# A change to a kernel

A Trainium2 kernel in Tile for eight cores. Each change is traced through the code before it is run; then its result is given, and at the end why.

## The inputs

From the reference program:

~~~python
kernel_name = 'mk_recurrent_d1_jaxref_r8_e9e358'
_drawn_inputs = setup_float32
def setup_float32(seed: int=0):
    np.random.seed(seed)
    _w = jnp.asarray
    def _L0_attn_setup():
        import jax, jax.numpy as jnp
        import numpy as np
        D_MODEL = 128
        NUM_HEADS = 16
        HEAD_DIM = D_MODEL // NUM_HEADS
        WINDOW = 128
        SCALE = HEAD_DIM ** (-0.5)
        key = jax.random.key(0)
        ks = jax.random.split(key, 5)
        B, S = (2, 256)
        x = jax.random.normal(ks[0], (B, S, D_MODEL), dtype=jnp.float32)
        init = lambda k: jax.random.normal(k, (D_MODEL, D_MODEL), dtype=jnp.float32) * D_MODEL ** (-0.5)
        return {'x': x, 'Wq': init(ks[1]), 'Wk': init(ks[2]), 'Wv': init(ks[3]), 'Wo': init(ks[4])}
    _L0_attn_in = _L0_attn_setup()
    def _L0_ffn_setup():
        import jax, jax.numpy as jnp
        import numpy as np
        E, D, F = (8, 128, 512)
        B, S = (4, 256)
        def _layernorm(x, g, b, eps=1e-05):
            mu = jnp.mean(x, axis=-1, keepdims=True)
            var = jnp.var(x, axis=-1, keepdims=True)
            return (x - mu) * jax.lax.rsqrt(var + eps) * g + b
        key = jax.random.key(0)
        ks = jax.random.split(key, 5)
        return {'input_features': jax.random.normal(ks[0], (B, S, D), jnp.float32), 'centroids': jax.random.normal(ks[1], (E, D), jnp.float32) * 0.1, 'ln_g': jnp.ones((E, D), jnp.float32), 'ln_b': jnp.zeros((E, D), jnp.float32), 'w1': jax.random.normal(ks[2], (E, F, D), jnp.float32) * (1.0 / np.sqrt(D).astype(np.float32)), 'b1': jnp.zeros((E, F), jnp.float32), 'w2': jax.random.normal(ks[3], (E, D, F), jnp.float32) * (1.0 / np.sqrt(F).astype(np.float32)), 'b2': jnp.zeros((E, D), jnp.float32)}
    _L0_ffn_in = _L0_ffn_setup()
    _d = {'L0_attn_x': _L0_attn_in['x'], 'L0_attn_Wq': _L0_attn_in['Wq'], 'L0_attn_Wk': _L0_attn_in['Wk'], 'L0_attn_Wv': _L0_attn_in['Wv'], 'L0_attn_Wo': _L0_attn_in['Wo'], 'L0_ffn_centroids': _L0_ffn_in['centroids'], 'L0_ffn_ln_g': _L0_ffn_in['ln_g'], 'L0_ffn_ln_b': _L0_ffn_in['ln_b'], 'L0_ffn_w1': _L0_ffn_in['w1'], 'L0_ffn_b1': _L0_ffn_in['b1'], 'L0_ffn_w2': _L0_ffn_in['w2'], 'L0_ffn_b2': _L0_ffn_in['b2']}
    _x0 = _d['L0_attn_x']
    _d['L0_attn_x'] = jax.random.normal(jax.random.fold_in(jax.random.key(0), 1), (4, 512, 128), dtype=_x0.dtype)
    del _x0
    return _d
def setup_float32(seed=0):
    import zlib
    import numpy as np
    out = dict(_drawn_inputs(seed))
    spreads = {'L0_ffn_ln_g': (1.0, 0.6),
     'L0_ffn_ln_b': (0.0, 0.8),
     'L0_ffn_b1': (0.0, 0.8),
     'L0_ffn_b2': (0.0, 0.8)}
    factors = {}
    for name, (base, spread) in spreads.items():
        noise = np.random.default_rng([zlib.crc32(name.encode()), seed]).standard_normal(out[name].shape)
        drawn = base * np.exp(spread * noise) if base else spread * noise
        out[name] = jnp.asarray(drawn.astype(out[name].dtype))
    for name, factor in factors.items():
        out[name] = (out[name] * factor).astype(out[name].dtype)
    return out
def setup_inputs():
    return {k: jnp.asarray(v).astype(jnp.bfloat16) for k, v in setup_float32(0).items()}
~~~

## The kernel

This version passes the check below.

~~~python
import numpy as np
import ml_dtypes
import concourse.bass as bass
from concourse import mybir
from concourse.libnrt import PhysicalAddress, logical_to_physical_core_id
from concourse.replica_groups import get_dma_mask_from_physical
from concourse.kernels.custom_comms.mesh import tile_mesh_allgather_device
BF = mybir.dt.bfloat16
F32 = mybir.dt.float32
U32 = mybir.dt.uint32
I32 = mybir.dt.int32
ALU = mybir.AluOpType
ACTF = mybir.ActivationFunctionType
AX = mybir.AxisListType
EPS = 1e-5
SCALE = 8.0 ** -0.5
BIG = 1e30
CAP = 64
SAFE = 64.0
GROUPS = [list(range(8))]
def input_shard_spec():
    all8 = ("core_a", "core_b", "hbm")
    return {
        "L0_attn_x": (("core_a", "core_b"), None, None),
        "L0_ffn_ln_g": (all8, None),
        "L0_ffn_ln_b": (all8, None),
        "L0_ffn_w1": (all8, None, None),
        "L0_ffn_b1": (all8, None),
        "L0_ffn_w2": (all8, None, None),
    }
def kernel(tc, ins, outs):
    nc = tc.nc
    x = ins["L0_attn_x"]
    out = outs[0]
    eye = np.eye(128, dtype=np.float32)
    k_np = np.zeros((128, 476), np.float32)
    k_np[:, 0:128] = eye
    k_np[:, 128:256] = eye[::-1]
    for p in range(128):
        k_np[p, 256 + (p // 8) % 4] = 1.0
    k_np[:, 260:268] = np.arange(8)
    k_np[:, 268:284] = np.tile(256 * np.arange(8), 2)
    k_np[:, 332:460] = np.triu(np.ones((128, 128)))
    for p in range(128):
        k_np[p, 460 + p // 8] = 1.0
    s_row = (256 * np.arange(8)[:, None] + np.arange(1, CAP + 1)[None, :]).reshape(1, 512)
    s_np = np.zeros((128, 644), np.float32)
    s_np[:, 0:512] = s_row
    s_np[:, 512:516] = s_row.reshape(4, 128).T
    s_np[:, 516:644] = eye
    c_s = nc.inline_tensor(s_np.astype(np.float16), name="c_slots")
    c_k = nc.inline_tensor(k_np.astype(ml_dtypes.bfloat16), name="c_const")
    nc.scalar.preload_act_table_set("natural_log_exp_and_others")
    with (
        tc.tile_pool(name="sb", bufs=1) as sb,
        tc.tile_pool(name="wp", bufs=10) as wkp,
        tc.tile_pool(name="wh", bufs=4) as wkh,
        tc.psum_pool(name="ps", bufs=1) as ps,
    ):
        def pair(tag, shape, dt, name):
            return ps.tile(shape, dt, name=name, tag=tag)
        def bank(tag, shape, dt, name):
            return ps.tile(shape, dt, name=name, tag=tag)
        x4 = sb.tile([128, 4, 128], BF, name="x4")
        nc.sync.dma_start(out=x4[:], in_=x[0].rearrange("(k p) d -> p k d", p=128))
        cid = sb.tile([128, 476], BF, name="cid")
        nc.scalar.dma_start(out=cid[:], in_=c_k[:, :])
        ident = cid[:, 0:128]
        base = cid[:, 268:284]
        tri = cid[:, 332:460]
        heads = cid[:, 460:476]
        wnat = sb.tile([128, 4, 128], BF, name="wnat")
        nc.sync.dma_start(out=wnat[:, 1, :], in_=ins["L0_attn_Wk"][:, :])
        nc.scalar.dma_start(out=wnat[:, 0, :], in_=ins["L0_attn_Wq"][:, :])
        w1n = sb.tile([128, 4, 128], BF, name="w1n")
        nc.sync.dma_start(out=w1n[:].rearrange("p c d -> p (c d)"), in_=ins["L0_ffn_w1"][0].rearrange("(p c) d -> p (c d)", c=4))
        w2n = sb.tile([128, 512], BF, name="w2n")
        nc.scalar.dma_start(out=w2n[:], in_=ins["L0_ffn_w2"][0])
        nc.sync.dma_start(out=wnat[:, 2, :], in_=ins["L0_attn_Wv"][:, :])
        nc.sync.dma_start(out=wnat[:, 3, :], in_=ins["L0_attn_Wo"][:, :])
        F16 = mybir.dt.float16
        kc = sb.tile([128, 644], F16, name="kc")
        nc.sync.dma_start(out=kc[:], in_=c_s[:, :])
        keys = kc[:, 0:512]
        gb = sb.tile([128, 2], BF, name="gb")
        nc.gpsimd.dma_start(out=gb[:, 0:1], in_=ins["L0_ffn_ln_g"][0].rearrange("(p o) -> p o", o=1))
        nc.gpsimd.dma_start(out=gb[:, 1:2], in_=ins["L0_ffn_ln_b"][0].rearrange("(p o) -> p o", o=1))
        b1r = sb.tile([128, 512], BF, name="b1r")
        nc.vector.memset(b1r[:], 0.0)
        nc.gpsimd.dma_start(out=b1r[0:1, :], in_=ins["L0_ffn_b1"][:, :])
        cent = sb.tile([128, 128], BF, name="cent")
        nc.vector.memset(cent[:], 0.0)
        nc.gpsimd.dma_start(out=cent[0:8, :], in_=ins["L0_ffn_centroids"][:, :])
        b2n = sb.tile([128, 128], BF, name="b2n")
        nc.vector.memset(b2n[:], 0.0)
        nc.gpsimd.dma_start(out=b2n[0:8, :], in_=ins["L0_ffn_b2"][:, :])
        E = mybir.EngineType
        order = tc.manual_schedule(engines={E.PE, E.Activation, E.DVE, E.Pool})
        order.__enter__()
        zeros = sb.tile([128, 512], BF, name="zeros")
        nc.vector.memset(zeros[:], 0.0)
        warm = bank("y", [128, 512], F32, "warm")
        for i in range(7):
            nc.tensor.matmul(warm[:], lhsT=zeros[:, 0:128], rhs=zeros[:], start=True, stop=True, skip_group_check=True)
        vh = nc.vector.partition_id() % 2
        sh = nc.sync.partition_id() % 2
        xe = sb.tile([128, 256], BF, name="xe")
        nc.sync.dma_start(out=xe[0:64, :], in_=x[0][bass.ds(sh * 384, 128), :].rearrange("(p t) d -> p (t d)", t=2))
        nc.sync.dma_start(out=xe[64:128, :], in_=x[0][bass.ds(sh * 128 + 128, 128), :].rearrange("(p t) d -> p (t d)", t=2))
        ones = sb.tile([128, 128], BF, name="ones")
        nc.vector.memset(ones[:], 1.0)
        on128 = sb.tile([128, 128], BF, name="on128")
        nc.vector.memset(on128[:], 1.0 / 128.0)
        vaug = sb.tile([128, 3, 16, 9], BF, name="vaug")
        nc.vector.memset(vaug[:, :, :, 8:9], 1.0)
        every = sb.tile([128, 7, 256], BF, name="every")
        nc.vector.memset(every[:], 0.0)
        xa = x4[:, bass.ds(vh * 3, 1), :].rearrange("p o d -> p (o d)")
        xb_ = x4[:, bass.ds(vh + 1, 1), :].rearrange("p o d -> p (o d)")
        xc = x4[:, bass.ds(2 - vh, 1), :].rearrange("p o d -> p (o d)")
        xs = [xa, xb_, xc]
        st = sb.tile([128, 3, 6], F32, name="st")
        mv = sb.tile([128, 3, 2], F32, name="mv")
        vv = sb.tile([128, 5], F32, name="vv")
        rr = sb.tile([128, 5], F32, name="rr")
        half = sb.tile([128, 1], F32, name="half")
        nc.vector.memset(half[:], -0.5)
        z = sb.tile([128, 3, 128], BF, name="z")
        zr = sb.tile([128, 384], BF, name="zr")
        zw = pair("c", [128, 1024], F32, "zw")
        zps = zw[:, 0:512].bitcast(BF)
        wf = zw[:, 512:1024]
        wt = sb.tile([128, 3, 128], BF, name="wt")
        aps = pair("b", [128, 2048], BF, "aps")
        cf = sb.tile([128, 12], F32, name="cf")
        ij = sb.tile([128, 128], BF, name="ij")
        kT = sb.tile([128, 384], BF, name="kT")
        qb = sb.tile([128, 256], BF, name="qb")
        qm = sb.tile([128, 4, 256], BF, name="qm")
        w1t = sb.tile([128, 512], BF, name="w1t")
        wsend1 = sb.tile([128, 512], BF, name="wsend1")
        wsend2 = sb.tile([128, 512], BF, name="wsend2")
        def normal(b, r):
            nc.vector.tensor_scalar(out=z[:, b, :], in0=xs[b], scalar1=mv[:, b, 0:1], scalar2=rr[:, r:r + 1], op0=ALU.subtract, op1=ALU.mult)
        gbf = sb.tile([128, 2], F32, name="gbf")
        nc.gpsimd.tensor_copy(gbf[:], gb[:])
        gn = sb.tile([128, 1], F32, name="gn")
        nc.gpsimd.tensor_scalar(out=gn[:], in0=gbf[:, 1:2], scalar1=gbf[:, 0:1], scalar2=1.0 / 128.0, op0=ALU.subtract, op1=ALU.mult)
        mone = sb.tile([128, 256], BF, name="mone")
        nc.gpsimd.affine_select(out=mone[:, 128:256], in_=ones[:], pattern=[[1, 128]], base=0, channel_multiplier=-1, compare_op=ALU.is_ge, fill=0.0)
        nc.gpsimd.affine_select(out=mone[:, 0:128], in_=ones[:], pattern=[[-1, 128]], base=0, channel_multiplier=1, compare_op=ALU.is_ge, fill=0.0)
        wgt = sb.tile([128, 2, 128], BF, name="wgt")
        nc.gpsimd.memset(wgt[:], 0.0)
        fold = sb.tile([128, 128], BF, name="fold")
        nc.gpsimd.tensor_scalar(out=fold[:], in0=ident, scalar1=gbf[:, 0:1], scalar2=gn[:], op0=ALU.mult, op1=ALU.add)
        for i in range(2):
            nc.tensor.transpose(aps[:, i * 128:(i + 1) * 128], wnat[:, i, :], ident)
        wps = pair("a", [128, 2048], BF, "wps")
        for c in range(4):
            nc.tensor.transpose(wps[:, c * 128:(c + 1) * 128], w1n[:, c, :], ident)
        for b in range(2):
            nc.vector.bn_stats(st[:, b, :], xs[b])
        for b in range(2):
            nc.vector.bn_aggr(mv[:, b, :], st[:, b, :])
        nc.vector.tensor_scalar_add(vv[:, 0:2], mv[:, 0:2, 1], EPS)
        nc.vector.tensor_scalar(out=vv[:, 2:4], in0=mv[:, 0:2, 1], scalar1=1.0 + EPS, scalar2=EPS + EPS * EPS, op0=ALU.mult, op1=ALU.add)
        nc.scalar.activation(rr[:, 0:4], vv[:, 0:4], ACTF.Ln)
        nc.scalar.activation(rr[:, 0:4], rr[:, 0:4], ACTF.Exp, scale=-0.5)
        nc.scalar.preload_act_table_set("exp_and_others")
        nc.vector.tensor_copy(ij[:], cid[:, bass.ds(vh * 128, 128)])
        nc.vector.tensor_copy(cf[:], cid[:, 256:268])
        normal(0, 0)
        normal(1, 1)
        for b in range(2):
            nc.tensor.transpose(zps[:, b * 128:(b + 1) * 128], z[:, b, :], ij[:])
        nc.vector.tensor_copy(wt[:, 0:2, :].rearrange("p a b -> p (a b)"), aps[:, 0:256])
        nc.vector.bn_stats(st[:, 2, :], xs[2])
        for b in range(2):
            nc.tensor.transpose(aps[:, 512 + b * 128:640 + b * 128], z[:, b, :], ident)
        nc.tensor.transpose(aps[:, 768:896], cent[:], ident)
        nc.tensor.transpose(aps[:, 256:384], wnat[:, 2, :], ident)
        w2v = w2n[:].rearrange("d (p c) -> d c p", c=4)
        nc.vector.tensor_copy(zr[:, 0:256], zps[:, 0:256])
        nc.vector.bn_aggr(mv[:, 2, :], st[:, 2, :])
        zn = sb.tile([128, 256], BF, name="zn")
        nc.vector.tensor_copy(zn[:], aps[:, 512:768])
        nc.vector.tensor_scalar_add(vv[:, 4:5], mv[:, 2, 1:2], EPS)
        nc.gpsimd.tensor_tensor(out=rr[:, 4:5], in0=vv[:, 4:5], in1=half[:], op=ALU.pow)
        rat = sb.tile([128, 2], F32, name="rat")
        nc.gpsimd.tensor_tensor(out=rat[:], in0=vv[:, 0:2], in1=rr[:, 0:2], op=ALU.mult)
        nc.gpsimd.tensor_tensor(out=rat[:], in0=rat[:], in1=rr[:, 2:4], op=ALU.mult)
        centT = sb.tile([128, 8], BF, name="centT")
        nc.vector.tensor_copy(centT[:], aps[:, 768:776])
        qps = bank("o", [128, 512], F32, "qps")
        kps = bank("y", [128, 512], F32, "kps")
        nc.tensor.matmul(qps[:, 0:256], lhsT=wt[:, 0, :], rhs=zr[:, 0:256], start=True, stop=True)
        nc.tensor.matmul(kps[:, 0:256], lhsT=wt[:, 1, :], rhs=zr[:, 0:256], start=True, stop=True)
        nc.scalar.copy(w1t[:], wps[:, 0:512])
        nc.vector.tensor_scalar(out=qm[:, 0, :], in0=qps[:, 0:256], scalar1=cf[:, 0:1], scalar2=None, op0=ALU.mult)
        nc.scalar.copy(kT[:, 0:256], kps[:, 0:256])
        nc.tensor.matmul(wf, lhsT=fold[:], rhs=w1t[:], start=True, stop=False)
        nc.tensor.matmul(wf.rearrange("d (c p) -> d c p", c=4), lhsT=on128[:], rhs=b1r[:].rearrange("o (p c) -> o c p", c=4), start=False, stop=True)
        nc.scalar.copy(wsend1[:], wf)
        nc.vector.tensor_copy(qb[:], qps[:, 0:256])
        normal(2, 4)
        wot = sb.tile([128, 128], BF, name="wot")
        sqk = sb.tile([128, 384], BF, name="sqk")
        sqq = sb.tile([128, 256], BF, name="sqq")
        def qmask(m):
            nc.vector.tensor_scalar(out=qm[:, m, :], in0=qb[:], scalar1=cf[:, m:m + 1], scalar2=None, op0=ALU.mult)
        def squares_k():
            nc.vector.tensor_tensor(out=sqk[:], in0=kT[:], in1=kT[:], op=ALU.mult)
        wall1 = sb.tile([128, 8, 512], BF, name="wall1")
        wall2 = sb.tile([128, 8, 512], BF, name="wall2")
        coll = tc.collective(replica_groups=GROUPS, shared_outs=[wall1[:], wall2[:]], sems=2)
        cw = coll.__enter__()
        def send1():
            return cw.remote_dma_broadcast_einops(wall1[:], wsend1[:], remote_sem=cw.sems[0], repeat="R p f -> S p R f")
        def send2(i1):
            i2 = cw.remote_dma_broadcast_einops(wall2[:], wsend2[:], remote_sem=cw.sems[1], repeat="R p f -> S p R f")
            cw.wait_inc(cw.sems[0], i1, acquire=[wall1[:]])
            cw.wait_inc(cw.sems[1], i2, acquire=[wall2[:]])
            coll.__exit__(None, None, None)
        opened = []
        def pv(P, gi, c0, kb, qb, h):
            nc.tensor.matmul(ops[:, qb * 144 + h * 9:qb * 144 + h * 9 + 9], lhsT=P[:, gi, c0:c0 + 128], rhs=vaug[:, kb, h, :],
                             start=not opened, stop=False, skip_group_check=True)
            opened.append(1)
        def keep_ge(ap, sign, n):
            nc.gpsimd.affine_select(out=ap, in_=ap, pattern=[[0, n], [-sign, 128]], base=0, channel_multiplier=sign,
                                    compare_op=ALU.is_ge, fill=0.0)
        def less_max(S, gi, c0, qb, h, nm):
            nc.tensor.matmul(S[:, gi, c0:c0 + 128], lhsT=nm[:, qb, h:h + 1].to_broadcast([128, 128]), rhs=ident, start=False, stop=True, skip_group_check=True)
        class Unit:
            def __init__(self, kind, gp, m=None):
                self.kind, self.gp, self.m = kind, gp, m
                self.heads = (lambda gi, mm: 4 * (2 * gp + gi) + mm)
            def mm(self, tag, nm=None):
                S = self.S = pair(tag, [128, 2, 512], F32, "S")
                gp, m = self.gp, self.m
                kw = dict(stop=(nm is None), skip_group_check=True)
                if self.kind == "ab":
                    for kb in range(2):
                        for gi in range(2):
                            r = slice(32 * (2 * gp + gi), 32 * (2 * gp + gi) + 32)
                            nc.tensor.matmul(S[:, gi, kb * 256:kb * 256 + 256], lhsT=kT[r, kb * 128:kb * 128 + 128], rhs=qm[r, m, :], start=True, **kw)
                            for qb_ in range(2 if nm is not None else 0):
                                less_max(S, gi, kb * 256 + qb_ * 128, qb_, self.heads(gi, m), nm)
                else:
                    for m in range(4):
                        for gi in range(2):
                            r = slice(32 * (2 * gp + gi), 32 * (2 * gp + gi) + 32)
                            nc.tensor.matmul(S[:, gi, m * 128:m * 128 + 128], lhsT=kT[r, 256:384], rhs=qm[r, m, 128:256], start=True, **kw)
                            if nm is not None:
                                less_max(S, gi, m * 128, 1, self.heads(gi, m), nm)
            def exp(self):
                self.P = wkp.tile([128, 2, 512], BF, name="P")
                nc.scalar.activation(self.P[:], self.S[:], ACTF.Exp, scale=SCALE)
            def mask(self, dve=False):
                P = self.P
                if dve:
                    nc.vector.tensor_tensor(out=P[:, :, 128:384], in0=P[:, :, 128:384], in1=mone[:].unsqueeze(1).to_broadcast([128, 2, 256]), op=ALU.mult)
                    return
                if self.kind == "ab":
                    keep_ge(P[:, :, 128:256], 1, 2)
                    keep_ge(P[:, :, 256:384], -1, 2)
                else:
                    keep_ge(P[:].rearrange("p g (m q) -> p (g m) q", m=4), -1, 8)
            def pv(self):
                P = self.P
                for gi in range(2):
                    if self.kind == "ab":
                        h = self.heads(gi, self.m)
                        pv(P, gi, 0, 0, 0, h)
                        pv(P, gi, 384, 1, 1, h)
                        pv(P, gi, 128, 0, 1, h)
                        pv(P, gi, 256, 1, 0, h)
                    else:
                        for m in range(4):
                            pv(P, gi, m * 128, 2, 1, self.heads(gi, m))
            def all(self, tag, nm):
                self.mm(tag, nm)
                self.exp()
                self.mask()
                self.pv()
        bad = sb.tile([128, 4], F32, name="bad")
        bmax = sb.tile([1, 2], F32, name="bmax")
        badb = sb.tile([128, 2], F32, name="badb")
        flag = sb.tile([1, 1], I32, name="flag")
        def squares_q():
            nc.vector.tensor_tensor(out=sqq[:], in0=qb[:], in1=qb[:], op=ALU.mult)
        def bound_mm(aff):
            for i, src in enumerate([sqk[:, 0:128], sqk[:, 128:256], sqk[:, 256:384], sqq[:, 0:128], sqq[:, 128:256]]):
                nc.tensor.matmul(aff[:, 16 * i:16 + 16 * i], lhsT=src, rhs=heads, start=True, stop=True, skip_group_check=True)
        def bound(aff):
            nc.vector.tensor_reduce(out=bad[:, 0:1], in_=aff[:, 0:48], op=ALU.max, axis=AX.X)
            nc.vector.tensor_reduce(out=bad[:, 1:2], in_=aff[:, 48:80], op=ALU.max, axis=AX.X)
        def overflow():
            nc.vector.scalar_tensor_tensor(out=pos[:], in0=mif[:], scalar=-256.0, in1=key[:], op0=ALU.mult, op1=ALU.add)
            nc.vector.tensor_reduce(out=bad[:, 2:3], in_=pos[:], op=ALU.max, axis=AX.X)
            nc.vector.tensor_scalar(out=bad[:, 3:4], in0=bad[:, 2:3], scalar1=CAP + 0.5, scalar2=1e15, op0=ALU.is_gt, op1=ALU.mult)
            nc.vector.tensor_scalar(out=badb[:], in0=bad[:, 0:2], scalar1=bad[:, 3:4], scalar2=None, op0=ALU.add)
        def check():
            nc.gpsimd.tensor_reduce(out=bmax[:], in_=badb[:], op=ALU.max, axis=AX.C)
            nc.gpsimd.tensor_scalar(out=flag[:], in0=bmax[:, 0:1], scalar1=bmax[:, 1:2], scalar2=(SAFE / SCALE) ** 2, op0=ALU.mult, op1=ALU.is_gt)
        def late_mm():
            lps = pair("a", [128, 1024], F32, "lps")
            for b in range(2):
                nc.tensor.matmul(lps[:, 256 + b * 128:384 + b * 128], lhsT=wgt[:, b, :], rhs=ident, start=True, stop=True, skip_group_check=True)
                nc.tensor.matmul(lps[:, 512 + b * 128:640 + b * 128], lhsT=keyh[:, b:b + 1].to_broadcast([128, 128]), rhs=kc[:, 516:644], start=True, stop=True, skip_group_check=True)
            bound_mm(lps)
            return lps
        def vproj():
            vps = bank("o", [128, 512], F32, "vps")
            for b in range(3):
                nc.tensor.matmul(vps[:, b * 128:(b + 1) * 128], lhsT=zr[:, b * 128:(b + 1) * 128], rhs=wt[:, 2, :], start=True, stop=True)
            nc.tensor.matmul(vps[:, 384:512], lhsT=wt[:, 1, :], rhs=zr[:, 256:384], start=True, stop=True)
            return vps
        def vcopy(vps):
            nc.scalar.copy(vaug[:, :, :, 0:8], vps[:, 0:384].rearrange("p (b h c) -> p b h c", b=3, h=16))
        mx = sb.tile([128, 2, 8], F32, name="mx")
        mi = sb.tile([128, 2, 8], U32, name="mi")
        al = sb.tile([128, 2], F32, name="al")
        mif = sb.tile([128, 2], F32, name="mif")
        oneh = sb.tile([128, 2, 8], BF, name="oneh")
        wgT = sb.tile([128, 256], BF, name="wgT")
        ra = sb.tile([128, 2], F32, name="ra")
        u1 = sb.tile([128, 2, 128], BF, name="u1")
        posm = sb.tile([128, 2, 8], F32, name="posm")
        key = sb.tile([128, 2], F32, name="key")
        pos = sb.tile([128, 2], F32, name="pos")
        sel = sb.tile([128, 2, 8, 64], BF, name="sel")
        selT = sb.tile([128, 4, 256], BF, name="selT")
        keyh = sb.tile([128, 2], F16, name="keyh")
        krow = sb.tile([128, 256], F16, name="krow")
        kcol = sb.tile([128, 4], F32, name="kcol")
        nc.gpsimd.tensor_copy(kcol[:], kc[:, 512:516])
        usl = sb.tile([128, 512], BF, name="usl")
        iota8 = cf[:, 4:12].unsqueeze(1).to_broadcast([128, 2, 8])
        def aff_mm():
            aff = bank("y", [128, 512], F32, "aff")
            for b in range(2):
                nc.tensor.matmul(aff[:, b * 8:(b + 1) * 8], lhsT=zn[:, b * 128:(b + 1) * 128], rhs=centT[:], start=True, stop=True)
            return aff
        def route1(aff):
            nc.tensor.matmul(aff[:, 16:32], lhsT=ident, rhs=base, start=True, stop=False, skip_group_check=True)
            nc.tensor.matmul(aff[:, 16:24], lhsT=tri, rhs=oneh[:, 0, :], start=False, stop=True, skip_group_check=True)
            nc.tensor.matmul(aff[:, 24:32], lhsT=ones[:], rhs=oneh[:, 0, :], start=False, stop=False, skip_group_check=True)
            nc.tensor.matmul(aff[:, 24:32], lhsT=tri, rhs=oneh[:, 1, :], start=False, stop=True, skip_group_check=True)
        def route2(aff):
            nc.vector.tensor_tensor(out=posm[:], in0=aff[:, 16:32].rearrange("p (b e) -> p b e", b=2), in1=oneh[:], op=ALU.mult)
            nc.vector.tensor_reduce(out=key[:], in_=posm[:], op=ALU.max, axis=AX.X)
        def route4():
            for b in range(2):
                nc.vector.tensor_scalar(out=sel[:, b].rearrange("p e s -> p (e s)"), in0=keys, scalar1=key[:, b:b + 1], scalar2=None, op0=ALU.is_equal)
        def slots_mm():
            for b in range(2):
                nc.tensor.matmul(ups[:], lhsT=u1[:, b, :], rhs=sel[:, b].rearrange("p e s -> p (e s)"), start=(b == 0), stop=(b == 1))
        def slots(ups):
            nc.vector.tensor_copy(usl[:], ups[:])
        def selt(*slices):
            for q in slices:
                nc.vector.tensor_scalar(out=selT[:, q], in0=krow[:], scalar1=kcol[:, q:q + 1], scalar2=None, op0=ALU.is_equal)
        def expert1(hp, c):
                for e in range(8):
                    nc.tensor.matmul(hp[:, e * 64:(e + 1) * 64], lhsT=wall1[:, e, c * 128:(c + 1) * 128], rhs=usl[:, e * 64:(e + 1) * 64], start=True, stop=True)
        def relu(hp):
            hT = wkh.tile([128, 512], BF, name="hT")
            nc.vector.tensor_scalar_max(hT[:], hp[:, 0:512], 0.0)
            return hT
        def expert2(hT, c):
                for e in range(8):
                    o = 64 * (e % 2)
                    nc.tensor.matmul(yacc[o:o + 64, e // 2, :], lhsT=hT[:, e * 64:(e + 1) * 64], rhs=wall2[:, e, c * 128:(c + 1) * 128],
                                     start=(c == 0 and e < 2), stop=False, skip_group_check=True)
        rl = sb.tile([128, 2, 16], F32, name="rl")
        on = sb.tile([128, 2, 16, 8], BF, name="on")
        oT = sb.tile([128, 256], BF, name="oT")
        ysl = sb.tile([128, 4, 128], BF, name="ysl")
        th = sb.tile([128, 256], F32, name="th")
        w = sb.tile([128, 256], F32, name="w")
        gt = sb.tile([128, 256], BF, name="gt")
        res = sb.tile([128, 256], BF, name="res")
        def normalize():
            nc.vector.reciprocal(rl[:], ov[:, :, :, 8])
            nc.vector.tensor_tensor(out=on[:], in0=ov[:, :, :, 0:8], in1=rl[:].unsqueeze(3).to_broadcast([128, 2, 16, 8]), op=ALU.mult)
        def mix():
            otps = pair("b", [128, 2048], BF, "otps")
            for b in range(2):
                nc.tensor.transpose(otps[:, b * 128:(b + 1) * 128], on[:, b].rearrange("p h c -> p (h c)"), ij[:])
            nc.vector.tensor_copy(oT[:], otps[:, 0:256])
        def spin(n):
            for i in range(n):
                nc.tensor.matmul(ops[:, 384:512], lhsT=zeros[:, 0:128], rhs=zeros[:, 0:128], start=False, stop=False, skip_group_check=True)
        def zero(t):
            nc.tensor.matmul(t, lhsT=zeros[:, 0:128], rhs=zeros[:], start=True, stop=True, skip_group_check=True)
        def y_mm():
            for t in range(2):
                y = yps[:, t * 128:(t + 1) * 128]
                nc.tensor.matmul(y, lhsT=zn[:, t:256:2], rhs=ident, start=(t == 0), stop=False, skip_group_check=True)
                nc.tensor.matmul(y, lhsT=wgT[:, t:256:2], rhs=b2n[:], start=False, stop=False, skip_group_check=True)
        def y_late():
            for t in range(2):
                y = yps[:, t * 128:(t + 1) * 128]
                for q in range(4):
                    nc.tensor.matmul(y, lhsT=selT[:, q, t:256:2], rhs=ysl[:, q, :], start=False, stop=(q == 3), skip_group_check=True)
        def gate():
            nc.scalar.activation(th[:], yps[:, 0:256], ACTF.Tanh, scale=0.5)
            nc.vector.scalar_tensor_tensor(out=w[:], in0=th[:], scalar=1.0, in1=yps[:, 0:256], op0=ALU.add, op1=ALU.mult)
        def project():
            for t in range(2):
                nc.tensor.matmul(sps[:, t * 128:(t + 1) * 128], lhsT=oT[:, t:256:2], rhs=wot[:], start=True, stop=True)
        def combine():
            nc.vector.scalar_tensor_tensor(out=gt[:], in0=sps[:, 0:256], scalar=0.5, in1=w[:], op0=ALU.mult, op1=ALU.mult)
            nc.vector.tensor_tensor(out=res[:], in0=gt[:], in1=xe[:], op=ALU.add)
        U = [Unit("ab", 0, 0), Unit("ab", 1, 0), Unit("ab", 0, 1), Unit("ab", 1, 1), Unit("ab", 0, 2), Unit("ab", 0, 3),
             Unit("c", 0), Unit("c", 1), Unit("ab", 1, 2), Unit("ab", 1, 3)]
        i1 = send1()
        aff = aff_mm()
        U[0].mm("a")
        for b in range(2):
            nc.vector.max(mx[:, b, :], aff[:, b * 8:(b + 1) * 8])
        nc.scalar.activation(al[:], mx[:, :, 0], ACTF.Tanh, scale=0.5)
        U[0].exp()
        for b in range(2):
            nc.vector.max_index(mi[:, b, :], mx[:, b, :], aff[:, b * 8:(b + 1) * 8])
        nc.tensor.transpose(aps[:, 896:1024], z[:, 2, :], ij[:])
        nc.vector.tensor_copy(zr[:, 256:384], aps[:, 896:1024])
        nc.vector.tensor_copy(wt[:, 2, :], aps[:, 256:384])
        U[1].mm("c")
        U[1].exp()
        for c in range(4):
            nc.tensor.transpose(aps[:, 1024 + c * 128:1152 + c * 128], w2v[:, c, :], ident)
        nc.vector.tensor_copy(mif[:], mi[:, :, 0])
        nc.vector.tensor_tensor(out=oneh[:], in0=iota8, in1=mif[:].unsqueeze(2).to_broadcast([128, 2, 8]), op=ALU.is_equal)
        qmask(1)
        nc.vector.tensor_copy(wsend2[:], aps[:, 1024:1536])
        nc.gpsimd.tensor_scalar(out=al[:], in0=al[:], scalar1=0.5, scalar2=0.5, op0=ALU.mult, op1=ALU.add)
        nc.gpsimd.tensor_tensor(out=ra[:], in0=rat[:], in1=al[:], op=ALU.mult)
        def gated(b, eng):
            eng.tensor_scalar(out=u1[:, b, :], in0=z[:, b, :], scalar1=ra[:, b:b + 1], scalar2=al[:, b:b + 1], op0=ALU.mult, op1=ALU.add)
        gated(0, nc.gpsimd)
        gated(1, nc.gpsimd)
        send2(i1)
        U[0].mask()
        vps = vproj()
        vcopy(vps)
        route1(aff)
        U[2].mm("b")
        U[2].exp()
        route2(aff)
        U[3].mm("a")
        U[3].exp()
        route4()
        nc.vector.tensor_copy(kT[:, 256:384], vps[:, 384:512])
        nc.gpsimd.tensor_tensor(out=wgt[:, :, 0:8], in0=oneh[:], in1=al[:].unsqueeze(2).to_broadcast([128, 2, 8]), op=ALU.mult)
        nc.gpsimd.tensor_copy(keyh[:], key[:])
        U[1].mask()
        ups = bank("y", [128, 512], F32, "ups")
        qmask(2)
        qmask(3)
        for i in range(2):
            zero(ups[:])
        slots_mm()
        ops = bank("o", [128, 512], F32, "ops")
        ov = ops[:, 0:288].rearrange("p (b h c) -> p b h c", b=2, h=16)
        U[0].pv()
        U[4].mm("c")
        U[4].exp()
        U[5].mm("b")
        U[5].exp()
        slots(ups)
        squares_k()
        squares_q()
        U[1].pv()
        U[2].mask()
        U[3].mask()
        U[4].mask()
        U[5].mask()
        h0 = bank("y", [128, 512], F32, "hp")
        expert1(h0, 0)
        t0 = relu(h0)
        lps = late_mm()
        nc.vector.tensor_copy(wgT[:], lps[:, 256:512])
        nc.vector.tensor_copy(krow[:], lps[:, 512:768])
        bound(lps)
        U[2].pv()
        spin(3)
        U[3].pv()
        U[6].mm("c")
        U[6].exp()
        h2 = bank("y", [128, 512], F32, "hp")
        expert1(h2, 2)
        t2 = relu(h2)
        U[7].mm("b")
        U[7].exp()
        h1 = pair("a", [128, 1024], F32, "hp")
        expert1(h1, 1)
        t1 = relu(h1)
        U[6].mask()
        U[7].mask()
        U[4].pv()
        U[8].mm("c")
        U[8].exp()
        yacc = bank("y", [128, 4, 128], F32, "yacc")
        expert2(t0, 0)
        h3 = pair("a", [128, 1024], F32, "hp")
        expert1(h3, 3)
        U[9].mm("b")
        U[9].exp()
        U[8].mask()
        overflow()
        check()
        t3 = relu(h3)
        selt(0, 1)
        expert2(t2, 2)
        expert2(t1, 1)
        expert2(t3, 3)
        U[5].pv()
        U[6].pv()
        selt(2)
        U[9].mask(dve=True)
        selt(3)
        yps = pair("c", [128, 1024], F32, "yps")
        nc.scalar.copy(ysl[:], yacc[:])
        for i in range(7, 10):
            U[i].pv()
        sps = pair("a", [128, 1024], F32, "sps")
        wops = sps[:, 768:1024].bitcast(BF)
        nc.tensor.transpose(wops[:, 0:128], wnat[:, 3, :], ident)
        nc.scalar.copy(wot[:], wops[:, 0:128])
        y_mm()
        normalize()
        y_late()
        mix()
        gate()
        project()
        rv = nc.values_load(flag[0:1, 0:1], engines=(E.PE, E.Activation, E.DVE, E.Pool), min_val=0, max_val=1)
        with tc.If(rv > 0) as cond:
            nl = sb.tile([128, 128], BF, name="nl")
            nu = sb.tile([128, 128], BF, name="nu")
            na = sb.tile([128, 128], BF, name="na")
            cz = sb.tile([128, 128], BF, name="cz")
            nc.gpsimd.memset(cz[:], 0.0)
            nc.gpsimd.memset(na[:], -BIG)
            nc.gpsimd.affine_select(out=nl[:], in_=cz[:], pattern=[[-1, 128]], base=0, channel_multiplier=1, compare_op=ALU.is_ge, fill=-BIG)
            nc.gpsimd.affine_select(out=nu[:], in_=cz[:], pattern=[[1, 128]], base=0, channel_multiplier=-1, compare_op=ALU.is_ge, fill=-BIG)
            mm = sb.tile([128, 2, 16], F32, name="mm")
            nm = sb.tile([128, 2, 16], BF, name="nm")
            mk = dict(skip_group_check=True)
            for h in range(16):
                m, r = h % 4, slice(32 * (h // 4), 32 * (h // 4) + 32)
                S = pair("b", [128, 2, 512], F32, "S")
                nc.tensor.matmul(S[:, 0, 256:384], lhsT=ident, rhs=na[:], start=True, stop=True, **mk)
                nc.tensor.matmul(S[:, 0, 0:256], lhsT=qm[r, m, 0:128], rhs=kT[r, 0:256], start=True, stop=False, **mk)
                nc.tensor.matmul(S[:, 0, 128:256], lhsT=ident, rhs=nl[:], start=False, stop=True, **mk)
                nc.tensor.matmul(S[:, 1, 0:384], lhsT=qm[r, m, 128:256], rhs=kT[r, 0:384], start=True, stop=False, **mk)
                nc.tensor.matmul(S[:, 1, 0:128], lhsT=ident, rhs=nu[:], start=False, stop=False, **mk)
                nc.tensor.matmul(S[:, 1, 256:384], lhsT=ident, rhs=nl[:], start=False, stop=True, **mk)
                nc.vector.tensor_reduce(out=mm[:, :, h], in_=S[:, :, 0:384], op=ALU.max, axis=AX.X)
            nc.vector.tensor_scalar(out=nm[:], in0=mm[:], scalar1=-1.0, scalar2=None, op0=ALU.mult)
            zero(ops[:])
            for m in range(4):
                for gp in range(2):
                    Unit("ab", gp, m).all("b", nm)
            for gp in range(2):
                Unit("c", gp).all("b", nm)
            normalize()
            mix()
            project()
            lost = sb.tile([128, 2, 8], BF, name="lost")
            full = sb.tile([128, 2], F32, name="full")
            nc.vector.tensor_scalar(out=full[:], in0=pos[:], scalar1=CAP + 0.5, scalar2=None, op0=ALU.is_gt)
            nc.vector.tensor_tensor(out=lost[:], in0=oneh[:], in1=full[:].unsqueeze(2).to_broadcast([128, 2, 8]), op=ALU.mult)
            tp2 = pair("b", [128, 2048], BF, "tp2")
            for b in range(2):
                nc.tensor.transpose(tp2[:, b * 128:(b + 1) * 128], u1[:, b, :], ident)
                nc.tensor.transpose(tp2[0:8, 256 + b * 128:384 + b * 128], lost[:, b, :], ident)
            uT = sb.tile([128, 256], BF, name="uT")
            ng = sb.tile([128, 256], BF, name="ng")
            nc.vector.tensor_copy(uT[:], tp2[:, 0:256])
            nc.vector.memset(ng[:], 0.0)
            nc.vector.tensor_scalar(out=ng[0:8, :], in0=tp2[0:8, 256:512], scalar1=BIG, scalar2=BIG, op0=ALU.mult, op1=ALU.subtract)
            for e in range(8):
                H = pair("b", [128, 4, 256], F32, "H")
                for c in range(4):
                    nc.tensor.matmul(H[:, c, :], lhsT=ident[:, e:e + 1].to_broadcast([128, 128]), rhs=ng[:], start=True, stop=False)
                    nc.tensor.matmul(H[:, c, :], lhsT=wall1[:, e, c * 128:(c + 1) * 128], rhs=uT[:], start=False, stop=True)
                hL = wkp.tile([128, 4, 256], BF, name="P")
                nc.vector.tensor_scalar_max(hL[:], H[:], 0.0)
                for c in range(4):
                    for t in range(2):
                        nc.tensor.matmul(yps[:, t * 128:(t + 1) * 128], lhsT=hL[:, c, t:256:2], rhs=wall2[:, e, c * 128:(c + 1) * 128],
                                         start=False, stop=False, skip_group_check=True)
            gate()
            combine()
        with cond.Else():
            combine()
        order.__exit__(None, None, None)
        with tc.collective(replica_groups=GROUPS, shared_outs=[every[:]], sems=1, stream="out") as cc_:
            recv = cc_.sems[0]
            for arm in tc.SwitchCoreId([mybir.EngineType.Pool], n=512):
                rank = arm.logical % 8
                dst = PhysicalAddress.from_phys(
                    logical_to_physical_core_id(arm.logical - rank, arm.node_id_4), node_id=arm.node_id_4)
                if rank != 0:
                    mask = get_dma_mask_from_physical(arm.pa.phys, dst.phys)
                    for b in range(2):
                        d = 64 * (b ^ (rank & 1))
                        cc_.remote_dma(every[d:d + 64, rank - 1, :], res[64 * b:64 * b + 64, :], remote_sem=recv, dma_engine_mask=mask,
                                       pid=dst.pnc, routing_id=dst.rid)
                else:
                    cc_.wait_entry_barrier(synchronizes=[every[:]])
                    n_inc = 0
                    for r in range(1, 8):
                        src = logical_to_physical_core_id(arm.logical + r, arm.node_id_4)
                        n_inc += 2 * bin(get_dma_mask_from_physical(src, arm.pa.phys)).count("1")
                    cc_.wait_inc(recv, n_inc, acquire=[every[:]])
        orow = out[:, :, :].rearrange("a s d -> (a s) d").rearrange("(k p t) d -> p k (t d)", p=128, t=2)
        nc.scalar.dma_start(out=orow[:, 0, :], in_=res[:])
        nc.sync.dma_start(out=orow[:, 1:8, :], in_=every[:])
~~~

## The check

Each version is built for the chip and then run in the instruction-level simulator with its race detector on. The run must end, and the outputs must be finite and agree with the reference within bounds. A version can fail by a data race, a semaphore race, a deadlock, NaN or inf, wrong values, a read of memory that it has not written, or a refusal by the build. The simulator fills memory that was never written with NaN and refuses most reads of bytes that still belong to an earlier tile. Tile gives a tile its slot at its first write; tiles of one tag take their slots in the order in which the code first writes them, while other ready work may be reordered; a deadlock over slots is found when the kernel is built.

## Change 1, to the kernel above

~~~diff
--- before.py
+++ after.py
@@ -384,10 +384,12 @@
         def normalize():
             nc.vector.reciprocal(rl[:], ov[:, :, :, 8])
             nc.vector.tensor_tensor(out=on[:], in0=ov[:, :, :, 0:8], in1=rl[:].unsqueeze(3).to_broadcast([128, 2, 16, 8]), op=ALU.mult)
-        def mix():
+        def turn():
             otps = pair("b", [128, 2048], BF, "otps")
             for b in range(2):
                 nc.tensor.transpose(otps[:, b * 128:(b + 1) * 128], on[:, b].rearrange("p h c -> p (h c)"), ij[:])
+            return otps
+        def turned(otps):
             nc.vector.tensor_copy(oT[:], otps[:, 0:256])
         def spin(n):
             for i in range(n):
@@ -532,9 +534,7 @@
         y_mm()
         normalize()
         y_late()
-        mix()
-        gate()
-        project()
+        otps = turn()
         rv = nc.values_load(flag[0:1, 0:1], engines=(E.PE, E.Activation, E.DVE, E.Pool), min_val=0, max_val=1)
         with tc.If(rv > 0) as cond:
             nl = sb.tile([128, 128], BF, name="nl")
@@ -566,7 +566,7 @@
             for gp in range(2):
                 Unit("c", gp).all("b", nm)
             normalize()
-            mix()
+            turned(turn())
             project()
             lost = sb.tile([128, 2, 8], BF, name="lost")
             full = sb.tile([128, 2], F32, name="full")
@@ -595,6 +595,9 @@
             gate()
             combine()
         with cond.Else():
+            turned(otps)
+            gate()
+            project()
             combine()
         order.__exit__(None, None, None)
         with tc.collective(replica_groups=GROUPS, shared_outs=[every[:]], sems=1, stream="out") as cc_:
~~~

### Trace

1. The hunks in order.
 - Hunk 1 splits `mix()` in two. `turn()` takes a PSUM tile `otps` of tag `"b"`, transposes `on` into it and returns it. `turned(otps)` copies `otps[:, 0:256]` into `oT`.
 - Hunk 2 removes `mix()`, `gate()` and `project()` ahead of the `If` and leaves `otps = turn()`. The tile `otps` on tag `"b"` is now written before the branch and not read there.
 - Hunk 3 replaces `mix()` in the `If` arm with `turned(turn())`, a second `otps` on tag `"b"`.
 - Hunk 4 gives the `Else` arm `turned(otps)`, `gate()`, `project()` ahead of `combine()`. It touches `otps` (`"b"`), `oT`, `wot`, `th`, `w`, `yps` (`"c"`) and `sps` (`"a"`).

2. Hunk 1, operands. `otps` is `[128, 2048]` BF, 4096 bytes per partition, two banks. The transposes write columns 0:128 and 128:256 in bf16 from a bf16 input. `turned` is a DVE copy, PSUM to SBUF, 256 columns of bf16. DVE may read PSUM. These are the instructions of the old `mix()`, only divided, so no operand becomes illegal.

3. PSUM accounting. `psum_pool(name="ps", bufs=1)` gives each tag one slot. Tags `a`, `b`, `c` are 4096 bytes each (for example `[128, 2, 512]` F32), two banks apiece, and `o` and `y` take one bank each. That is 2+2+2+1+1 = 8 banks, and the Trainium skill gives 8 banks per partition. There is no spare slot: two live tiles of tag `"b"` cannot both exist.

4. Hunk 2, what waits on the removed work. `project()` wrote `sps[:, 0:256]` and `gate()` wrote `w`, both read by `combine()` in each arm. Is either arm left without a writer? In the `If` arm, `project()` runs after `turned(turn())` and `gate()` stands before `combine()`. In the `Else` arm, `gate()` and `project()` are now printed before `combine()`. So `w` and `sps` have writers on both paths, and `oT` is written by `turned` before `project()` in both. That closes.

5. Values on the `Else` path. `yps` is complete after `y_late()`, and `gate()` reads it. `wot` comes from `nc.scalar.copy(wot[:], wops[:, 0:128])` before the branch. `sps` columns 0:256 lie in the first bank of tag `"a"`, and `wops` starts at fp32 column 768, in the second, so `start=True` in `project()` does not touch it. The arithmetic equals the old one.

6. Values on the `If` path. Formerly `gate()` ran once before the branch and again inside. The inner one overwrote `th` and `w`, so dropping the first changes nothing. The correction matmuls still accumulate into `yps` after `y_late()`. `normalize()` in the arm rewrites `on`, which the early `turn()` read on PE before it; that is a plain write-after-read that Tile tracks. `zero(ops[:])` comes after the outer `normalize()` reads `ov`. Values close here too.

7. Lifetime of the outer `otps` on tag `"b"`. Before the change, the copy inside `mix()` was the last access, ahead of `values_load`. The slot was then free when the arm's first `S = pair("b", [128, 2, 512], F32, "S")` was written. After the change the accesses are: two transposes in `otps = turn()` before the branch, then `turned(otps)` in `with cond.Else():`. A tile's release depends on all its accessors, so the release of `otps` now follows the read in the `Else` arm.

8. Who asks for tag `"b"` between those two points? In the `If` arm, for h = 0, `S = pair("b", ...)` is first written by `nc.tensor.matmul(S[:, 0, 256:384], lhsT=ident, rhs=na[:], ...)`. With one slot, that write needs `otps` released. The h loop makes 16 such tiles, of which h = 7 and h = 15 only wait for their predecessor. Eight `Unit("ab", ...)` and two `Unit("c", ...)` follow with `.all("b", nm)`, then the inner `otps`, `tp2`, and eight `H` tiles. All of them stand behind the h = 0 write.

9. Can the `Else` read be taken ahead of the `If` arm's first `S`? The order of the code puts the whole `If` block first, and a conditional block is scheduled as a discrete unit whose instructions do not interleave with those outside. `order = tc.manual_schedule(...)` is also still open for PE and DVE, the engines of these instructions. So `S` for h = 0 waits for the release of `otps`, the release waits for `turned(otps)` in the `Else`, and that instruction is placed after the `If` block containing the waiting write. This is a cycle over the one slot of tag `"b"`.

10. Does it help that only one arm runs at run time? The slots are assigned while the kernel is built, where both arms are laid out one after the other. The value of `flag` is not known there. A scheduler that released a tile separately on each arm would escape the cycle; nothing printed gives such a release, and the tile object `otps` has a single list of accessors. The cycle therefore does not depend on inputs and is met at build.

11. The other tiles shared by the two arms, tested the same way. `yps` (`"c"`) is read by `gate()` in both arms, and no new tile of tag `"c"` is made in the `If` arm. `sps` (`"a"`) is written in both, and the arm makes no tile of tag `"a"`. `ops` (`"o"`) has no successor. `oT`, `th` and `w` have their own tags in `sb`, first written in the `If` arm and again in the `Else`, as `res` was already. Only `"b"` has both a tile live across the branch and new tiles inside it.

12. Semaphores and collectives. The `every` collective and `res` stores are untouched, and no hand-written wait is added or removed. No race is found there.

13. Weighing. The operands, values and the data order on each path hold. The one fault is `otps` held on the single slot of tag `"b"` until the `Else` arm, while the `If` arm, laid out earlier, needs that slot for `S` at h = 0. It is independent of schedule and data. The forecast is a slot deadlock found at build; the remaining doubt is a per-arm release by the builder.

Verdict before the run: it deadlocks (chance of passing: 9 in 100).

### Result

The version deadlocked.

~~~text
concourse.bass_interp.DeadlockException: Deadlock detected!
Tile S_664 (needed by I-665, InstMatmult from kernel.py::554) is waiting for a slot of tag 'b' of pool 'ps' (bufs=1); all of that tag's slots are held by otps_633.
If the tiles on a line above must be live at the same time, raise bufs= for their tag or give some of them another tag.
Core 0, ins I-666, InstMatmult from kernel.py::555 deadlocked waiting for instruction I-665, InstMatmult from kernel.py::554 to start in instruction I-666
Core 0, ins I-667, InstMatmult from kernel.py::556 deadlocked waiting for instruction I-666, InstMatmult from kernel.py::555 to start in instruction I-667
Core 0, ins I-667, InstMatmult from kernel.py::556 deadlocked waiting for instruction I-665, InstMatmult from kernel.py::554 to start in instruction I-667
Core 0, ins I-668, InstMatmult from kernel.py::557 deadlocked waiting for instruction I-665, InstMatmult from kernel.py::554 to start in instruction I-668
Core 0, ins I-668, InstMatmult from kernel.py::557 deadlocked waiting for instruction I-667, InstMatmult from kernel.py::556 to start in instruction I-668
Core 0, ins I-668, InstMatmult from kernel.py::557 deadlocked waiting for instruction I-666, InstMatmult from kernel.py::555 to start in instruction I-668
Core 0, ins I-669, InstMatmult from kernel.py::558 deadlocked waiting for instruction I-667, InstMatmult from kernel.py::556 to start in instruction I-669
Core 0, ins I-669, InstMatmult from kernel.py::558 deadlocked waiting for instruction I-665, InstMatmult from kernel.py::554 to start in instruction I-669
Core 0, ins I-669, InstMatmult from kernel.py::558 deadlocked waiting for instruction I-666, InstMatmult from kernel.py::555 to start in instruction I-669
Core 0, ins I-669, InstMatmult from kernel.py::558 deadlocked waiting for instruction I-668, InstMatmult from kernels/tile_own_3
~~~

## Trying a fix

Steps 7 to 9 found this fault: `otps_633` is the outer `otps`, and `S_664`, needed by I-665, is the h = 0 score tile in the `If` arm. The early transposes need bytes outside tag `'b'`; the second bank of `sps` is idle once `wot` is copied.

~~~diff
--- before.py
+++ after.py
@@ -386,5 +386,5 @@
             nc.vector.tensor_tensor(out=on[:], in0=ov[:, :, :, 0:8], in1=rl[:].unsqueeze(3).to_broadcast([128, 2, 16, 8]), op=ALU.mult)
         def turn():
-            otps = pair("b", [128, 2048], BF, "otps")
+            otps = sps[:, 512:768].bitcast(BF)
             for b in range(2):
                 nc.tensor.transpose(otps[:, b * 128:(b + 1) * 128], on[:, b].rearrange("p h c -> p (h c)"), ij[:])
~~~

No tile of tag `"b"` then lives across the branch. The view takes fp32 columns 512:768 of `sps`, of which the transposes fill 128; `project()` writes 0:256 in the other bank and `wops` starts at 768. `sps` was already live across both arms, so no slot is added. The new risk is `wops` sharing the bank, where Tile orders the ScalarE copy before the transposes. A second fault in the tiles shared by both arms, such as `oT`, `th` and `w`, seems unlikely. Chance of passing: 88 in 100.

The patched version passed the check.

The pass confirms that moving `otps` off tag `"b"` cures the fault; the patched version was not run on a chip. All moves into the `Else` arm stay. Given up is the separate bank: the early transposes now share one with `wops` and follow the copy into `wot`. The inner `turn()` moves as well, which no run tested alone. The second bank of `yps` is another candidate, since the code uses only its columns 0:256; no run tried it.

## Why change 1 failed

A tile keeps its slot until its last accessor, and an accessor in the `Else` arm counts although only one arm runs. A tile of the same tag that the `If` arm first writes then needs a second slot. The rule comes from the message together with the one-slot pool in the code. Before the change, `mix()` did its copy ahead of the branch, so the slot was free when the arm began.

On a chip. The build stops while the instructions are being ordered, so no program exists and nothing reaches a chip.

The trace in hindsight. The forecast was right. Step 9 decided it; steps 7 and 8 supplied the release and the competing request. The aside in step 8 misleads: it singles out h = 7 and h = 15, while every h from 1 to 15 only waits for its predecessor; the forecast does not rest on it. Step 10 left open a separate release on each arm, a guess about the builder; the message settles that none frees the slot. The trace named no second fault, and the pass of the patched version shows none.

To carry over. When a read of a tile is moved into an `Else` arm, check whether the `If` arm printed before it first writes another tile of the same tag, and whether the pool has a slot for both at once.
